# A change to a kernel

A Trainium2 kernel in Tile. Each change is traced through the code before it is run; then its result is given, and at the end why.

## The inputs

From the reference program:

~~~python
kernel_name = 'mk_adaln_ffn_d2_seqx_r8_e472f6'
~~~

The reference program's inputs, by name, type and shape:

~~~text
x: float32 [32, 128, 128]
cond_1024: float32 [32, 128]
L0_cond_gate_w: float32 [384, 4]
L0_cond_gate_b: float32 [4]
L0_cond_time_w: float32 [128, 8]
L0_cond_time_b: float32 [8]
L0_cond_ew1: float32 [4, 128, 512]
L0_cond_eb1: float32 [4, 512]
L0_cond_ew2: float32 [4, 512, 128]
L0_cond_eb2: float32 [4, 128]
L0_cond_sw1: float32 [128, 512]
L0_cond_sb1: float32 [512]
L0_cond_sw2: float32 [512, 128]
L0_cond_sb2: float32 [128]
L0_ffn_w_router: float32 [128, 8]
L0_ffn_w_gating: float32 [128, 8]
L0_ffn_w_gate: float32 [8, 128, 512]
L0_ffn_w_up: float32 [8, 128, 512]
L0_ffn_w_down: float32 [8, 512, 128]
L1_cond_W_router: float32 [8, 256]
L1_cond_router_bias: float32 [8]
L1_cond_s_w1: float32 [2, 256, 128]
L1_cond_s_w3: float32 [2, 256, 128]
L1_cond_s_w2: float32 [2, 128, 256]
L1_cond_r_w1: float32 [8, 128, 128]
L1_cond_r_w2: float32 [8, 128, 128]
L1_ffn_U1: float32 [128, 32]
L1_ffn_V1: float32 [32, 512]
L1_ffn_b1: float32 [512]
L1_ffn_U2: float32 [512, 32]
L1_ffn_V2: float32 [32, 128]
L1_ffn_b2: float32 [128]
~~~

## The kernel

This version passes the check below.

~~~python
from contextlib import ExitStack
import numpy as np
import concourse.bass as bass
import concourse.tile as tile
from concourse import mybir
from concourse._compat import with_exitstack
F32 = mybir.dt.float32
I32 = mybir.dt.int32
AF = mybir.ActivationFunctionType
ALU = mybir.AluOpType
AX = mybir.AxisListType
P = 128
B, S, D = 32, 128, 128
BB = 4
TB = BB * S
NB = B // BB
SB = 4
NS = NB // SB
NT = B * S // P
H = 512
NC = H // P
E0, EF, E1 = 4, 8, 8
NHEAD = S // 3
NPROP = S - 2 * NHEAD
ORDER = np.r_[0:NHEAD, 2 * NHEAD : S, NHEAD : 2 * NHEAD]
NO_WRIST = (0, NHEAD + NPROP)
NO_HEAD = (NHEAD, S)
EXPERTS = (0, 3, 1, 2)
SEEN = ((0, S), (0, S), NO_WRIST, NO_HEAD)
NFULL = 2
NSEEN = NHEAD + NPROP
NPAIR = B
LEAST = NPAIR - E0 // 2
NSLOT = 2 * NPAIR + E0
PAIR = (("w1", H), ("w2", NC * D), ("eb1", NC), ("eb2", 1))
COLS = (
    ("sb1", NC), ("sb2", 1), ("b1", NC), ("b2", 1),
    ("gate_w", 3 * E0), ("cond", B), ("time_w", 2 * E0), ("wr", 32), ("r1x", 32), ("r1t", E1),
    ("u1", 32), ("u2", NC * 32),
    ("slot", NSLOT), ("odd", B // 2), ("earlier", B), ("batch", 1),
)
COLS32 = (("v1", H), ("v2", D))
ROWS = (("gate_b", E0), ("time_b", 2 * E0), ("rbias", E1))
def columns(cols):
    out, at = {}, 0
    for name, n in cols:
        out[name] = slice(at, at + n)
        at += n
    return out, at
AT, NCOLS = columns(COLS)
AT32, NCOLS32 = columns(COLS32)
ATROW, NROW = columns(ROWS)
ATP, NPCOLS = columns(PAIR)
@with_exitstack
def adaln_ffn(
    ctx: ExitStack, tc: tile.TileContext, x, packed, packed32, row, eye,
    experts, sw1, sw2, w_gate, w_up, w_down, s_w1, s_w3, s_w2, r_w1, r_w2, out,
):
    nc = tc.nc
    V = nc.vector
    cpool = ctx.enter_context(tc.tile_pool(name="const", bufs=1))
    wpool = ctx.enter_context(tc.tile_pool(name="weights", bufs=1))
    apool = ctx.enter_context(tc.tile_pool(name="acts", bufs=1))
    work = ctx.enter_context(tc.tile_pool(name="work", bufs=2))
    dram = ctx.enter_context(tc.tile_pool(name="dram", bufs=1, space=bass.MemoryType.DRAM))
    psum = ctx.enter_context(tc.tile_pool(name="psum", bufs=1, space=bass.MemoryType.PSUM))
    NM, NY = 6, 2
    banks = psum.tile([P, NM + NY, TB], F32, tag="banks", name="banks", bufs=1)
    taken = {"mm": 0, "y": 0}
    def mm_tile(name):
        taken["mm"] += 1
        return banks[:, (taken["mm"] - 1) % NM, :]
    def y_tile(name):
        taken["y"] += 1
        return banks[:, NM + (taken["y"] - 1) % NY, :]
    def mm_banks(n):
        at = -(-taken["mm"] // 2) * 2
        if at % NM + n > NM:
            at = -(-at // NM) * NM
        taken["mm"] = at + n
        return banks[:, at % NM : at % NM + n, :]
    def const(shape, name, dtype=F32):
        return cpool.tile(shape, dtype, tag=name, name=name)
    xall = apool.tile([P, NB * TB + NHEAD], F32, tag="x", name="xall")
    c0all = apool.tile([P, NB * TB + NHEAD], F32, tag="c", name="c0all")
    V.memset(c0all[:, : TB // 2], 1.0)
    for _ in range(4):
        nc.tensor.matmul(
            banks[:, NM + 1, : TB // 2], lhsT=c0all[:, :P], rhs=c0all[:, : TB // 2], start=True, stop=True
        )
    par = const([P, NCOLS], "par")
    par32 = const([P, NCOLS32], "par32")
    rows = const([P, NROW], "rows")
    sw1_t = wpool.tile([P, H], F32, tag="sw1", name="sw1_t")
    sw2_t = wpool.tile([P, NC, D], F32, tag="sw2", name="sw2_t")
    wg_t = wpool.tile([P, EF, H], F32, tag="wg", name="wg_t")
    wu_t = wpool.tile([P, EF, H], F32, tag="wu", name="wu_t")
    wd_t = wpool.tile([P, EF, NC, D], F32, tag="wd", name="wd_t")
    xT = [xall[:, b * TB : (b + 1) * TB] for b in range(NB)]
    c0T = [c0all[:, b * TB : (b + 1) * TB] for b in range(NB)]
    ident = const([P, P], "ident")
    half, rest_w = slice(0, TB // 2), slice(P, H)
    nc.scalar.dma_start(out=sw1_t[:, :P], in_=sw1[:, :P])
    nc.sync.dma_start(out=xT[0][:, half], in_=x[0][:, half])
    half = slice(TB // 2, TB)
    nc.scalar.dma_start(out=xT[0][:, half], in_=x[0][:, half])
    nc.sync.dma_start(out=sw1_t[:, rest_w], in_=sw1[:, rest_w])
    nc.scalar.dma_start(out=par, in_=packed)
    nc.sync.dma_start(out=xT[1], in_=x[1])
    nc.sync.dma_start(out=sw2_t, in_=sw2.rearrange("(c p) d -> p c d", p=P))
    for blk in range(2, NB):
        nc.sync.dma_start(out=xT[blk], in_=x[blk])
    nc.sync.dma_start(out=rows, in_=row.partition_broadcast(P))
    nc.sync.dma_start(out=ident, in_=eye)
    for e in range(EF):
        nc.sync.dma_start(out=wg_t[:, e, :], in_=w_gate[e])
        nc.sync.dma_start(out=wu_t[:, e, :], in_=w_up[e])
        nc.sync.dma_start(out=wd_t[:, e, :, :], in_=w_down[e].rearrange("(c p) d -> p c d", p=P))
    for j in range(SB):
        nc.sync.dma_start(out=par32[32 * j : 32 * (j + 1), :], in_=packed32)
    downs_t = [work.tile([P, TB], F32, tag="fin", name=f"downs{i}", bufs=4) for i in range(3)]
    for to, w in zip(downs_t, (s_w2, r_w2[: E1 // 2], r_w2[E1 // 2 :])):
        n = w.shape[0]
        nc.sync.dma_start(out=to.rearrange("p (e f) -> p e f", e=n), in_=w.rearrange("e d f -> d e f"))
    def col(name, i=0, n=1):
        return par[:, AT[name].start + i : AT[name].start + i + n]
    ones = const([B, P], "ones")
    nc.gpsimd.memset(ones, 1.0)
    tri = const([P, E1, E1], "tri")
    nc.gpsimd.memset(tri, 0.0)
    for e in range(1, E1):
        nc.gpsimd.memset(tri[:, e, :e], 1.0)
    tri0 = const([P, E0, E0], "tri0")
    nc.gpsimd.memset(tri0, 0.0)
    for e in range(E0):
        for j in range(E0):
            if EXPERTS[j] < EXPERTS[e]:
                nc.gpsimd.memset(tri0[:, e, j : j + 1], 1.0)
    def batches(t):
        return t.rearrange("p (b t) -> p b t", b=BB)
    def top2(scores, n, T, E, tag, tri):
        shape = [n, T, E, E]
        gt = work.tile(shape, F32, tag=f"gt{tag}", name=f"gt{tag}", bufs=1)
        eq = work.tile(shape, F32, tag=f"eq{tag}", name=f"eq{tag}", bufs=1)
        others = scores.unsqueeze(2).to_broadcast(shape)
        own = scores.unsqueeze(3).to_broadcast(shape)
        before = tri[:n, :E, :E].unsqueeze(1).to_broadcast(shape)
        V.tensor_tensor(gt, others, own, ALU.is_gt)
        V.tensor_tensor(eq, others, own, ALU.is_equal)
        V.tensor_tensor(eq, eq, before, ALU.mult)
        V.tensor_tensor(gt, gt, eq, ALU.add)
        rank = work.tile([n, T, E], F32, tag=f"rank{tag}", name=f"rank{tag}")
        V.tensor_reduce(rank, gt, AX.X, ALU.add)
        mask = work.tile([n, T, E], F32, tag=f"mask{tag}", name=f"mask{tag}")
        V.tensor_scalar(mask, rank, 1.5, None, ALU.is_lt)
        return mask
    def pipelined(units, up, down, after=None):
        held = up(*units[0])
        for i, unit in enumerate(units):
            nxt = up(*units[i + 1]) if i + 1 < len(units) else None
            down(*unit, held)
            if after is not None:
                after(*unit)
            held = nxt
    cT = par[:, AT["cond"]]
    sT = const([P, B], "sT")
    nc.scalar.activation(sT, cT, AF.Silu)
    full, hp, wp, head, prop, wrist = (const([P, B], n) for n in ("full", "hp", "wp", "hd", "pr", "wr"))
    def sums(blk):
        xb = batches(xT[blk])
        at = slice(blk * BB, (blk + 1) * BB)
        lo = 0
        for to, n in ((head, NHEAD), (prop, NPROP), (wrist, NHEAD)):
            V.tensor_reduce(to[:, at], xb[:, :, lo : lo + n], AX.X, ALU.add)
            lo += n
    between = {}
    def before(*point):
        for do in between.pop(point, ()):
            do()
    def by_columns(ps, w, x, n):
        for at in range(0, P, n):
            own = slice(at, at + n)
            mm = nc.tensor.matmul(ps[own, :], lhsT=w[:, own], rhs=x, start=True, stop=True)
            if n < 64:
                tc.keep_in_program_order(mm)
    fold = const([P, 4 + E1, 32], "fold")
    def fold_ahead():
        ps = mm_tile("foldT_ps")
        for i, w in enumerate(downs_t):
            tc.keep_in_program_order(
                nc.tensor.matmul(ps[32 * i : 32 * (i + 1), :], lhsT=par[:, AT["u1"]], rhs=w, start=True, stop=True)
            )
        t = work.tile([P, 2, TB], F32, tag="gT", name="foldT")[:96, 0, :]
        V.tensor_copy(t, ps[:96, :])
        held["foldT"] = t
    def fold_down():
        t = held.pop("foldT")
        ps = mm_tile("fold_ps")
        for k in range(4):
            nc.tensor.transpose(ps[:, k * P : k * P + 96], t[:, k * P : (k + 1) * P], ident[:96, :96])
        back = ps.rearrange("p (k n) -> p k n", k=4)
        V.tensor_scalar(fold[:, :4, :], back[:, :, :32], 0.125, None, ALU.mult)
        for i in (1, 2):
            V.tensor_scalar(
                fold[:, 4 * i : 4 * (i + 1), :], back[:, :, 32 * i : 32 * (i + 1)], 0.25, None, ALU.mult
            )
    FIRST = NB - 3
    def shared_up(blk):
        h = work.tile([P, NC, TB], F32, tag="h", name=f"hs0_{blk}", bufs=3)
        ps = [mm_tile(f"us_{blk}_{c}") for c in range(NC)]
        for c in range(NC):
            before("up", "s", blk, c)
            nc.tensor.matmul(ps[c], lhsT=sw1_t[:, c * P : (c + 1) * P], rhs=xT[blk], start=True, stop=True)
            nc.scalar.activation(h[:, c, :], ps[c], AF.Gelu_apprx_tanh, bias=col("sb1", c))
        if blk < 2:
            for b in range(4 * blk, 4 * blk + 4):
                sums(b)
        return h
    def shared_down(blk, h):
        y = y_tile(f"ys_{blk}")
        for c in range(NC):
            before("down", "s", blk, c)
            nc.tensor.matmul(y, lhsT=sw2_t[:, c, :], rhs=h[:, c, :], start=(c == 0), stop=(c == NC - 1))
        if blk >= FIRST:
            V.scalar_tensor_tensor(c0T[blk], y, col("sb2"), c0T[blk], ALU.add, ALU.add)
        else:
            V.tensor_scalar(c0T[blk], y, col("sb2"), None, ALU.add)
    gl = const([B, 1, E0], "gl")
    gl2 = gl.rearrange("p o e -> p (o e)")
    tsb = const([B, E1], "tsb")
    def cond_gates():
        V.tensor_tensor(hp, head, prop, ALU.add)
        V.tensor_tensor(wp, wrist, prop, ALU.add)
        V.tensor_tensor(full, hp, wrist, ALU.add)
        V.tensor_scalar(full, full, 1.0 / S, None, ALU.mult)
        V.tensor_scalar(hp, hp, 1.0 / float(NSEEN), None, ALU.mult)
        V.tensor_scalar(wp, wp, 1.0 / float(NSEEN), None, ALU.mult)
        gps = mm_tile("gate_ps")
        for i, agg in enumerate((full, hp, wp)):
            nc.tensor.matmul(
                gps[:B, :E0], lhsT=agg, rhs=col("gate_w", i * E0, E0), start=(i == 0), stop=(i == 2)
            )
        mps = mm_tile("mod_ps")
        nc.tensor.matmul(mps[:B, : 2 * E0], lhsT=sT, rhs=col("time_w", 0, 2 * E0), start=True, stop=True)
        tps = mm_tile("t_ps")
        nc.tensor.matmul(tps[:B, :E1], lhsT=cT, rhs=col("r1t", 0, E1), start=True, stop=True)
        V.tensor_copy(tsb, tps[:B, :E1])
        mod = const([B, 2 * E0], "mod")
        stat = const([B, 4], "stat")
        V.tensor_tensor(gl2, gps[:B, :E0], rows[:B, ATROW["gate_b"]], ALU.add)
        V.tensor_tensor(mod, mps[:B, : 2 * E0], rows[:B, ATROW["time_b"]], ALU.add)
        V.tensor_scalar(mod[:, :E0], mod[:, :E0], 1.0, None, ALU.add)
        V.tensor_tensor(gl2, gl2, mod[:, :E0], ALU.mult)
        V.tensor_tensor(gl2, gl2, mod[:, E0:], ALU.add)
        V.tensor_reduce(stat[:, 0:1], gl2, AX.X, ALU.max)
        V.tensor_scalar(gl2, gl2, stat[:, 0:1], None, ALU.subtract)
        nc.scalar.activation(gl2, gl2, AF.Exp)
        V.tensor_reduce(stat[:, 1:2], gl2, AX.X, ALU.add)
        V.reciprocal(stat[:, 2:3], stat[:, 1:2])
        V.tensor_scalar(gl2, gl2, stat[:, 2:3], None, ALU.mult)
        chosen = top2(gl, B, 1, E0, "c", tri0)
        V.tensor_tensor(gl, gl, chosen, ALU.mult)
        V.tensor_reduce(stat[:, 3:4], gl2, AX.X, ALU.add)
        V.tensor_scalar(stat[:, 3:4], stat[:, 3:4], 1e-08, None, ALU.add)
        V.reciprocal(stat[:, 2:3], stat[:, 3:4])
        V.tensor_scalar(gl2, gl2, stat[:, 2:3], None, ALU.mult)
        held["chosen"] = chosen.rearrange("p o e -> p (o e)")
    gate_of = const([P, NSLOT], "gate_of")
    batch_at = const([1, NSLOT], "batch_at", I32)
    expert_at = const([1, NPAIR], "expert_at", I32)
    numbers = const([1, 2 + E0], "numbers", I32)
    slot_sums = const([B, 2 * NSLOT + NPAIR + 2 + E0], "slot_sums")
    def schedule():
        chosen = held["chosen"]
        ps = mm_tile("order_ps")
        earlier = par[:B, AT["earlier"]]
        nc.tensor.matmul(ps[:B, :E0], lhsT=earlier, rhs=chosen, start=True, stop=True)
        nc.tensor.matmul(ps[:B, E0 : 2 * E0], lhsT=ones[:, :B], rhs=chosen, start=True, stop=True)
        n = const([B, 2 * E0], "n")
        pos = const([B, E0], "pos")
        odd = const([B, E0, B // 2], "odd")
        V.tensor_copy(n, ps[:B, : 2 * E0])
        total = n[:, E0:]
        shape = [B, E0, B // 2]
        V.tensor_tensor(
            odd, total.unsqueeze(2).to_broadcast(shape),
            par[:B, AT["odd"]].unsqueeze(1).to_broadcast(shape), ALU.is_equal,
        )
        sums = slot_sums
        counts = sums[:, 2 * NSLOT + NPAIR :]
        odds = counts[:, 2:]
        V.tensor_reduce(odds, odd, AX.X, ALU.add)
        V.tensor_tensor(total, total, odds, ALU.subtract)
        shape = [B, E0, E0]
        off = const(shape, "off")
        V.tensor_tensor(off, tri[:B, :E0, :E0], total.unsqueeze(1).to_broadcast(shape), ALU.mult)
        V.tensor_reduce(pos, off, AX.X, ALU.add)
        V.tensor_tensor(pos, pos, n[:, :E0], ALU.add)
        alone = const([B, 2 * E0], "alone")
        V.tensor_tensor(alone[:, :E0], n[:, :E0], total, ALU.is_ge)
        V.tensor_tensor(alone[:, E0:], par[:B, AT["slot"]][:, 2 * NPAIR :], pos, ALU.subtract)
        V.tensor_tensor(alone[:, E0:], alone[:, E0:], alone[:, :E0], ALU.mult)
        V.tensor_tensor(pos, pos, alone[:, E0:], ALU.add)
        shape = [B, E0, NSLOT]
        at = work.tile(shape, F32, tag="gtr", name="at", bufs=1)
        part = work.tile(shape, F32, tag="eqr", name="part", bufs=1)
        V.tensor_tensor(
            at, pos.unsqueeze(2).to_broadcast(shape),
            par[:B, AT["slot"]].unsqueeze(1).to_broadcast(shape), ALU.is_equal,
        )
        V.tensor_tensor(at, at, chosen.unsqueeze(2).to_broadcast(shape), ALU.mult)
        V.tensor_tensor(part, at, gl2.unsqueeze(2).to_broadcast(shape), ALU.mult)
        V.tensor_reduce(sums[:, :NSLOT], part.rearrange("p e s -> p s e"), AX.X, ALU.add)
        V.tensor_reduce(sums[:, NSLOT : 2 * NSLOT], at.rearrange("p e s -> p s e"), AX.X, ALU.add)
        starts = sums[:, NSLOT : 2 * NSLOT]
        V.tensor_scalar(starts, starts, par[:B, AT["batch"]], None, ALU.mult)
        V.scalar_tensor_tensor(starts, at[:, E0 - 1, :], float(NO_HEAD[0]), starts, ALU.mult, ALU.add)
        first = at[:, :, : 2 * NPAIR].rearrange("p e (q t) -> p e t q", t=2)[:, :, 0, :]
        pairs = sums[:, 2 * NSLOT : 2 * NSLOT + NPAIR]
        V.tensor_scalar(pairs, first[:, 1, :], float(P), None, ALU.mult)
        for e in range(2, E0):
            V.scalar_tensor_tensor(pairs, first[:, e, :], float(e * P), pairs, ALU.mult, ALU.add)
        V.tensor_reduce(counts[:, 0:1], total[:, :NFULL], AX.X, ALU.add)
        V.tensor_reduce(counts[:, 1:2], total, AX.X, ALU.add)
        V.tensor_scalar(counts[:, :2], counts[:, :2], 0.5, None, ALU.mult)
    def spread_slots():
        ps = mm_tile("slots_ps")
        n = slot_sums.shape[-1]
        nc.tensor.matmul(ps[:, :n], lhsT=ones, rhs=slot_sums, start=True, stop=True)
        V.tensor_copy(batch_at, ps[:1, NSLOT : 2 * NSLOT])
        V.tensor_copy(expert_at, ps[:1, 2 * NSLOT : 2 * NSLOT + NPAIR])
        V.tensor_scalar(numbers, ps[:1, 2 * NSLOT + NPAIR : n], 1.0 / B, None, ALU.mult)
        V.tensor_copy(gate_of, ps[:, :NSLOT])
        E = mybir.EngineType
        engines = (E.PE, E.Activation, E.DVE)
        batch["full"], batch["pairs"], *batch["alone"] = registers(numbers, 0, engines, NPAIR, 2 + E0)
        for i in range(NW - 1):
            fetch(i)
        for q in UNITS[:AHEAD]:
            gather(q)
    tl = const([P, B, E1], "tl")
    def spread_times():
        diag = work.tile([B, B, E1], F32, tag="pT", name="diag", bufs=1)
        V.tensor_tensor(
            diag, tsb.unsqueeze(1).to_broadcast([B, B, E1]),
            ident[:B, :B].unsqueeze(2).to_broadcast([B, B, E1]), ALU.mult,
        )
        ps = mm_tile("tl_ps")
        n = B * E1
        nc.tensor.matmul(ps[:, :n], lhsT=ones, rhs=diag.rearrange("p a b -> p (a b)"), start=True, stop=True)
        V.tensor_copy(tl.rearrange("p a b -> p (a b)"), ps[:, :n])
    def registers(of, i, engines, top, n=4):
        return nc.values_load_multi_w_load_instructions(
            of[:, i : i + n], engines=engines, min_val=0, max_val=top,
            skip_runtime_bounds_check_because="sums of 0/1 times constants, within bounds by construction",
        )[1]
    weights, slots, batch = {}, {}, {}
    UNITS = list(range(NPAIR))
    for e in reversed(range(E0)):
        UNITS.insert((e + 1) * LEAST // (E0 + 1), NPAIR + e)
    def fetch(i):
        q = UNITS[i]
        i %= NW
        if i < 4:
            w = wpool.tile([P, NPCOLS], F32, tag=f"w{i}", name=f"w_{q}")
        else:
            w = work.tile([P, NPCOLS], F32, tag="bsum", name=f"w_{q}", bufs=2)
        if q < NPAIR:
            if q % 4 == 0:
                batch["e"] = registers(expert_at, q, [mybir.EngineType.SP], (E0 - 1) * P)
            of = bass.ds(batch["e"][q % 4], P)
        else:
            of = slice((q - NPAIR) * P, (q - NPAIR + 1) * P)
        nc.sync.dma_start(out=w, in_=experts[of, :])
        weights[q] = w
    def gather(q):
        first = 2 * q if q < NPAIR else NPAIR + q
        batch[q] = registers(
            batch_at, first, [mybir.EngineType.DVE], (B - 1) * S + NO_HEAD[0], slots_of(q)
        )
        x = work.tile([P, 2, S], F32, tag="bc", name=f"x_{q}", bufs=4)
        for i, at in enumerate(batch[q]):
            V.tensor_copy(x[:, i, :], xall[:, bass.ds(at, S)])
        slots[q] = x
    def slots_of(q):
        return 2 if q < NPAIR else 1
    NW = 6
    AHEAD = 2
    def sized(q, step):
        if q < NPAIR:
            with tc.If(batch["full"] > q) as cond:
                step(2, S)
            with cond.Else():
                step(2, NSEEN)
        else:
            e = q - NPAIR
            with tc.If(batch["alone"][e] > 0):
                step(1, S if e < NFULL else NSEEN)
    def up_of(q, h, ps):
        w, x = weights[q], slots.pop(q)
        def step(m, n):
            for c in range(NC):
                w1 = w[:, ATP["w1"]][:, c * P : (c + 1) * P]
                nc.tensor.matmul(ps[c][:, :m, :n], lhsT=w1, rhs=x[:, :m, :n], start=True, stop=True)
            for c in range(NC):
                bias = w[:, ATP["eb1"]][:, c : c + 1]
                nc.scalar.activation(h[:, c, :m, :n], ps[c][:, :m, :n], AF.Gelu_apprx_tanh, bias=bias)
        return step
    def down_of(q, h, y, t):
        w = weights.pop(q)
        def step(m, n):
            for c in range(NC):
                w2 = w[:, ATP["w2"]][:, c * D : (c + 1) * D]
                nc.tensor.matmul(
                    y[:, :m, :n], lhsT=w2, rhs=h[:, c, :m, :n], start=(c == 0), stop=(c == NC - 1)
                )
            V.tensor_scalar(t[:, :m, :n], y[:, :m, :n], w[:, ATP["eb2"]], None, ALU.add)
            for i, at in enumerate(batch[q]):
                acc = c0all[:, bass.ds(at, n)]
                s = 2 * q + i if q < NPAIR else NPAIR + q
                V.scalar_tensor_tensor(acc, t[:, i, :n], gate_of[:, s : s + 1], acc, ALU.mult, ALU.add)
        return step
    def by_slot(t):
        return t[:, : 2 * S].rearrange("p (s t) -> p s t", s=2)
    def unit_up(q):
        i = UNITS.index(q)
        if i + NW - 1 < len(UNITS):
            fetch(i + NW - 1)
        for ahead in UNITS[i + AHEAD : i + AHEAD + 1]:
            gather(ahead)
        h = work.tile([P, NC, 2, S], F32, tag="h", name=f"h0_{q}", bufs=3)
        sized(q, up_of(q, h, [by_slot(mm_tile(f"u_{q}_{c}")) for c in range(NC)]))
        return h
    def unit_down(q, h):
        y = by_slot(y_tile(f"y0_{q}"))
        t = work.tile([P, 2, S], F32, tag="tmp", name=f"t0_{q}", bufs=3)
        sized(q, down_of(q, h, y, t))
    def more_pairs():
        h = work.tile([P, NC, 2, S], F32, tag="h", name="h0_more", bufs=3)
        t = work.tile([P, 2, S], F32, tag="tmp", name="t0_more", bufs=3)
        ps = [by_slot(mm_tile(f"u_more_{c}")) for c in range(NC)]
        y = by_slot(y_tile("y0_more"))
        def pair(q):
            up, down = up_of(q, h, ps), down_of(q, h, y, t)
            def both(m, n):
                up(m, n)
                down(m, n)
            sized(q, both)
        with tc.If(batch["pairs"] > LEAST):
            pair(LEAST)
            with tc.If(batch["pairs"] > LEAST + 1):
                pair(LEAST + 1)
    lg = const([P, NT, 2 * EF], "lg")
    def logits_ahead(name, w, src, sb):
        ps = mm_tile(f"{name}_ps{sb}")
        for j in range(SB):
            nc.tensor.matmul(ps[32 * j : 32 * (j + 1), :], lhsT=w, rhs=src[SB * sb + j], start=True, stop=True)
        t = work.tile([P, TB], F32, tag="lgT", name=f"{name}T{sb}", bufs=1)
        V.tensor_copy(t, ps)
        held[name, sb] = t
    def logits(name, w, src, sb):
        if (name, sb) not in held:
            logits_ahead(name, w, src, sb)
        t = held.pop((name, sb))
        back = mm_tile(f"{name}_b{sb}")
        for b in range(BB):
            nc.tensor.transpose(back[:, b * P : (b + 1) * P], t[:, b * S : (b + 1) * S], ident)
        return back.rearrange("p (b j r) -> p j b r", b=BB, j=SB)
    def of_sb(t, sb):
        return t[:, sb * SB * BB : (sb + 1) * SB * BB, :]
    def split(t):
        return t.rearrange("p (j b) e -> p j b e", b=BB)
    def gates_to_dram(kind, sb):
        gates, name = held.pop((kind, sb)), f"{kind}g{sb}"
        ps = mm_tile(f"{name}_ps")
        nc.tensor.transpose(ps[:, :P], gates.rearrange("p e b -> p (e b)"), ident)
        t = work.tile([P, P], F32, tag="gsb", name=f"{name}_sb", bufs=1)
        V.tensor_copy(t, ps[:, :P])
        d = dram.tile([P, P], F32, tag=name, name=name)
        nc.sync.dma_start(out=d, in_=t)
        in_dram[kind, sb] = d.rearrange("(e b) t -> e (b t)", e=E1)
    def ffn_logits(sb):
        l = of_sb(lg, sb)
        V.tensor_copy(split(l), logits("lg", par[:, AT["wr"]], c0T, sb)[:, :, :, : 2 * EF])
        n = SB * BB
        groups = l.rearrange("p t (g e) -> p (t g) e", g=2)
        mx = work.tile([P, 2 * n], F32, tag="mx", name=f"mx{sb}", bufs=1)
        V.tensor_reduce(mx, groups, AX.X, ALU.max)
        V.tensor_tensor(groups, groups, mx.unsqueeze(2).to_broadcast([P, 2 * n, EF]), ALU.subtract)
        V.tensor_scalar(l[:, :, EF:], l[:, :, EF:], 10.0, None, ALU.mult)
    def ffn_gates(sb):
        l = of_sb(lg, sb)
        n = SB * BB
        groups = l.rearrange("p t (g e) -> p (t g) e", g=2)
        shape = [P, 2 * n, EF]
        mx = work.tile([P, 2 * n], F32, tag="mx", name=f"sm{sb}", bufs=1)
        cw = work.tile([P, n, EF], F32, tag="cw", name=f"cw{sb}", bufs=1)
        cwT = work.tile([P, EF, n], F32, tag="cwT", name=f"cwT{sb}", bufs=1)
        nc.scalar.activation(l, l, AF.Exp)
        V.tensor_reduce(mx, groups, AX.X, ALU.add)
        V.reciprocal(mx, mx)
        V.tensor_tensor(groups, groups, mx.unsqueeze(2).to_broadcast(shape), ALU.mult)
        V.tensor_tensor(cw, l[:, :, :EF], l[:, :, EF:], ALU.mult)
        V.tensor_reduce(mx[:, :n], cw, AX.X, ALU.add)
        V.tensor_scalar(mx[:, :n], mx[:, :n], 1e-09, None, ALU.add)
        V.reciprocal(mx[:, :n], mx[:, :n])
        V.tensor_tensor(
            cwT.rearrange("p e b -> p b e"), cw, mx[:, :n].unsqueeze(2).to_broadcast([P, n, EF]), ALU.mult
        )
        held["f", sb] = cwT
    def fetch_rows(blk):
        sb, j = divmod(blk, SB)
        t = work.tile([P, 2, TB], F32, tag="gT", name=f"fgT{blk}")
        rows = in_dram["f", sb].rearrange("(g k) t -> k g t", g=2)
        for k in range(4):
            nc.sync.dma_start(
                out=t[32 * k : 32 * k + 1, :, :], in_=rows[k : k + 1, :, j * TB : (j + 1) * TB]
            )
        return t
    held, in_dram, fgates = {}, {}, {}
    def first_rows():
        gates_to_dram("f", 0)
        fgates[0] = fetch_rows(0)
    between.update({
        ("up", "s", FIRST, 2): [more_pairs],
        ("up", "s", 2, 2): [cond_gates],
        ("up", "s", 3, 0): [schedule],
        ("up", "s", 4, 0): [spread_slots],
        ("down", "s", 3, 1): [spread_times],
        ("up", "s", FIRST + 1, 2): [lambda: logits_ahead("lg", par[:, AT["wr"]], c0T, 0), fold_ahead],
        ("down", "s", FIRST, 0): [lambda: ffn_logits(0), fold_down],
        ("down", "s", FIRST, 3): [lambda: ffn_gates(0)],
        ("down", "s", FIRST + 1, 0): [first_rows],
    })
    nc.gpsimd.memset(c0all[:, FIRST * TB :], 0.0)
    nc.gpsimd.memset(xall[:, NB * TB :], 0.0)
    L0 = {"s": (shared_up, shared_down), "p": (unit_up, unit_down)}
    units = [("s", b) for b in range(FIRST)] + [("p", q) for q in UNITS[: LEAST - NPAIR]]
    units += [("s", b) for b in range(FIRST, NB)]
    pipelined(units, lambda k, i: L0[k][0](i), lambda k, i, h: L0[k][1](i, h))
    def spread(row, name):
        bc = work.tile([P, TB], F32, tag="bc", name=name, bufs=4)
        nc.gpsimd.partition_broadcast(bc, row)
        return bc
    def glu(ps_gate, ps_up, h, name):
        s = work.tile([P, TB], F32, tag="sg", name=name, bufs=4)
        silu = nc.scalar.activation(s, ps_gate, AF.Silu)
        V.tensor_tensor(h, s, ps_up, ALU.mult)
        return silu
    l1 = const([P, NT, E1], "l1")
    HALF = TB // 2
    a_sums = [wpool.tile([P, EF, 2, D // 2], F32, tag=f"w{i}", name=f"a_sum{i}") for i in range(3)]
    upper = slice(D // 2, D)
    lower = slice(0, D // 2)
    def a_quarters(e):
        w = wd_t[:, e]
        a11, a12, a21, a22 = (w[:, k, m] for m in (lower, upper) for k in (slice(0, 2), slice(2, 4)))
        s1, s2, s4 = (t[:, e] for t in a_sums)
        return a11, a12, a21, a22, s1, s2, s4
    def a_prepare(e):
        a11, a12, a21, a22, s1, s2, s4 = a_quarters(e)
        V.tensor_tensor(s1, a21, a22, ALU.add)
        V.tensor_tensor(s2, s1, a11, ALU.subtract)
        V.tensor_tensor(s4, a12, s2, ALU.subtract)
        V.tensor_tensor(a21, a11, a21, ALU.subtract)
    ffn_units = [(b, e) for b in range(NB) for e in range(EF)]
    gated, bcast, sums_of = {}, {}, {}
    def gate_ahead(i):
        if i < len(ffn_units):
            blk, e = ffn_units[i]
            g, k = divmod(e, 4)
            bcast[i] = spread(fgates[blk][32 * k : 32 * k + 1, g, :], f"fg_{blk}_{e}")
    def input_ahead(i):
        if i < len(ffn_units):
            blk, e = ffn_units[i]
            t = work.tile([P, TB], F32, tag="tmp", name=f"cg_{blk}_{e}", bufs=3)
            V.tensor_tensor(t, c0T[blk], bcast.pop(i), ALU.mult)
            gated[blk, e] = t
    def ffn_up(blk, e):
        i = blk * EF + e
        gate_ahead(i + 2)
        input_ahead(i + 1)
        h = work.tile([P, NC, TB], F32, tag="h", name=f"hf_{blk}_{e}", bufs=3)
        cg = gated.pop((blk, e))
        for c in range(NC):
            cs = slice(c * P, (c + 1) * P)
            g, u = mm_tile(f"g_{blk}_{e}_{c}"), mm_tile(f"u_{blk}_{e}_{c}")
            by_columns(g, wg_t[:, e, cs], c0T[blk], D // 2)
            by_columns(u, wu_t[:, e, cs], cg, D // 2)
            glu(g, u, h[:, c, :], f"sf_{blk}_{e}_{c}")
        b11, b12, b21, b22 = (h[:, k, n] for k in (slice(0, 2), slice(2, 4)) for n in (slice(0, HALF), slice(HALF, TB)))
        t = work.tile([P, 3, 2, HALF], F32, tag="bsum", name=f"t_{blk}_{e}", bufs=2)
        t2, t3, t4 = (t[:, j] for j in range(3))
        V.tensor_tensor(t3, b22, b12, ALU.subtract)
        V.tensor_tensor(b12, b12, b11, ALU.subtract)
        V.tensor_tensor(t2, b22, b12, ALU.subtract)
        V.tensor_tensor(t4, t2, b21, ALU.subtract)
        if blk == 0:
            a_prepare(e)
        if rest:
            rest.pop(0)()
        return b11, b12, b21, b22, t2, t3, t4
    def ffn_down(blk, e, b):
        if e == 0:
            sums_of[blk] = [y_tile(f"{n}_{blk}") for n in ("ya", "yb")]
        ya, yb = sums_of[blk]
        b11, t1, b21, b22, t2, t3, t4 = b
        a11, a12, s3, a22, s1, s2, s4 = a_quarters(e)
        m0, m1 = slice(0, HALF), slice(HALF, TB)
        def add(y, half, n, w, h, c, last):
            first = e == 0 and n == m0 and c == 0
            nc.tensor.matmul(
                y[half, n], lhsT=w[:, c, :], rhs=h[:, c, :], start=first, stop=(e == EF - 1 and last)
            )
        for y, n, low, up in ((ya, m0, (a11, b11), (s3, t3)), (ya, m1, (s2, t2), (a22, t4)), (yb, m0, (s1, t1), (s4, b22))):
            for c in range(2):
                add(y, lower, n, *low, c, n == m1 and c == 1)
                add(y, upper, n, *up, c, n == m1 and c == 1)
        add(yb, lower, m1, a12, b21, 0, True)
        add(yb, upper, m1, a12, b21, 1, True)
        if e == EF - 1:
            ffn_out(blk)
    def ffn_out(blk):
        ya, yb = sums_of.pop(blk)
        m0, m1 = slice(0, HALF), slice(HALF, TB)
        x = xT[blk]
        a = work.tile([P, TB], F32, tag="fin", name=f"ya_sb{blk}", bufs=4)
        b = work.tile([P, TB], F32, tag="fin", name=f"yb_sb{blk}", bufs=4)
        t = work.tile([P, TB], F32, tag="fin", name=f"yt_sb{blk}", bufs=4)
        nc.scalar.copy(a, ya)
        nc.scalar.copy(b[lower, :], yb[lower, :])
        nc.scalar.copy(t[lower, :], yb[upper, :])
        def common():
            V.tensor_tensor(a[lower, m1], a[lower, m1], a[lower, m0], ALU.add)
            V.tensor_tensor(b[lower, m0], b[lower, m0], a[lower, m1], ALU.add)
            nc.scalar.copy(t[upper, m0], a[lower, m1])
            nc.scalar.copy(t[upper, m1], b[lower, m0])
        def low():
            V.tensor_tensor(t[lower, m0], t[lower, m0], b[lower, m0], ALU.add)
            V.tensor_tensor(t[lower, m1], t[lower, m1], b[lower, m1], ALU.add)
            V.tensor_tensor(t[lower, m1], t[lower, m1], a[lower, m0], ALU.add)
            V.tensor_tensor(x[lower, m0], x[lower, m0], t[lower, m1], ALU.add)
            V.tensor_tensor(x[lower, m1], x[lower, m1], t[lower, m0], ALU.add)
        def high():
            V.tensor_tensor(a[upper, m1], a[upper, m0], a[upper, m1], ALU.subtract)
            V.tensor_tensor(t[upper, m0], t[upper, m0], a[upper, m1], ALU.add)
            V.tensor_tensor(t[upper, m1], t[upper, m1], a[upper, m0], ALU.add)
            V.tensor_tensor(x[upper, :], x[upper, :], t[upper, :], ALU.add)
        rest.extend([common, low, high])
    rest = []
    def l1_scores(sb):
        at = split(of_sb(l1, sb))
        V.tensor_tensor(at, logits("l1", par[:, AT["r1x"]], xT, sb)[:, :, :, :E1], split(of_sb(tl, sb)), ALU.add)
        sigmoid = nc.scalar.activation(of_sb(l1, sb), of_sb(l1, sb), AF.Sigmoid)
        if sb > 0:
            in_order(sigmoid)
    def after_ffn(blk, e):
        if (blk, e) == (0, 2):
            logits_ahead("lg", par[:, AT["wr"]], c0T, 1)
        if (blk, e) == (0, 3):
            ffn_logits(1)
            ffn_gates(1)
        if (blk, e) == (0, 5):
            gates_to_dram("f", 1)
        if e == 4 and blk + 1 < NB:
            fgates[blk + 1] = fetch_rows(blk + 1)
        if (blk, e) == (SB, 3):
            logits_ahead("l1", par[:, AT["r1x"]], xT, 0)
        if (blk, e) == (SB, 4):
            l1_scores(0)
        if (blk, e) == (SB, 6):
            route(0)
        if (blk, e) == (SB + 1, 0):
            gates_to_dram("r", 0)
    def route(sb):
        n = SB * BB
        s = of_sb(l1, sb)
        shape = [P, n, E1]
        sel = work.tile(shape, F32, tag="sel", name=f"sel{sb}", bufs=1)
        V.tensor_tensor(
            sel, s, rows[:, ATROW["rbias"]].unsqueeze(1).to_broadcast(shape), ALU.add
        )
        mask = top2(sel, P, n, E1, "r", tri)
        d = work.tile([P, 4, n], F32, tag="den", name=f"den{sb}", bufs=1)
        g1 = work.tile([P, E1, n], F32, tag="cwT", name=f"g1_{sb}", bufs=1)
        V.tensor_tensor(sel, s, mask, ALU.mult)
        V.tensor_reduce(d[:, 0, :], sel, AX.X, ALU.add)
        V.tensor_scalar(d[:, 1, :], d[:, 0, :], 1e-09, None, ALU.is_gt)
        V.tensor_scalar(d[:, 2, :], d[:, 0, :], 1e-09, None, ALU.add)
        V.reciprocal(d[:, 2, :], d[:, 2, :])
        V.tensor_tensor(d[:, 2, :], d[:, 2, :], d[:, 1, :], ALU.mult)
        V.tensor_scalar(d[:, 3, :], d[:, 1, :], -0.5, 0.5, ALU.mult, ALU.add)
        V.tensor_tensor(sel, sel, d[:, 2, :].unsqueeze(2).to_broadcast(shape), ALU.mult)
        V.tensor_tensor(mask, mask, d[:, 3, :].unsqueeze(2).to_broadcast(shape), ALU.mult)
        V.tensor_tensor(g1.rearrange("p e b -> p b e"), sel, mask, ALU.add)
        held["r", sb] = g1
    sws_t = [wpool.tile([P, 2, 2, P], F32, tag=f"sw{i + 1}", name=f"sws{i}") for i in range(2)]
    rw1_t = wpool.tile([P, E1, P], F32, tag="w3", name="rw1_t")
    for to, w in zip(sws_t, (s_w1, s_w3)):
        nc.sync.dma_start(out=to.rearrange("p e c f -> p e (c f)"), in_=w.rearrange("e d f -> d e f"))
    nc.sync.dma_start(out=rw1_t, in_=r_w1.rearrange("e d f -> d e f"))
    x1T = xT
    gate_ahead(0)
    gate_ahead(1)
    input_ahead(0)
    GROUPS = ((0, 4, TB), (4, 2, TB // 2), (6, 2, TB // 2))
    low_p, low_q_ps = {}, {}
    def in_order(inst):
        tc.keep_in_program_order(inst)
    tiny = const([1, 1], "tiny")
    def table(func):
        if held.get("table") != func:
            in_order(nc.scalar.activation(tiny, ones[:1, :1], func))
            held["table"] = func
    def blocks(group):
        first, n, _ = GROUPS[group]
        return range(first, first + n)
    def into(y, w, strips, first, last):
        for j, h in enumerate(strips):
            in_order(nc.tensor.matmul(y[32 * j : 32 * (j + 1)], lhsT=w, rhs=h, start=first, stop=last))
    def strips_of(h, group):
        n = GROUPS[group][2]
        return [h[:, b, at : at + n] for b in range(h.shape[1]) for at in range(0, TB, n)]
    def sh_up(group, k, of=None, h=None, later=None):
        e, c = divmod(k, 2)
        if h is None:
            h = work.tile([P, SB, TB], F32, tag="h", name=f"hs_{group}_{k}", bufs=3)
        for at, b in enumerate(blocks(group)):
            if of in (None, at):
                g, u = mm_tile(f"g1_{b}_{k}"), mm_tile(f"u1_{b}_{k}")
                by_columns(g, sws_t[0][:, e, c, :], x1T[b], 32)
                by_columns(u, sws_t[1][:, e, c, :], x1T[b], 32)
                def finish(g=g, u=u, at=at, b=b):
                    table(AF.Silu)
                    in_order(glu(g, u, h[:, at, :], f"s1_{b}_{k}"))
                finish() if later is None else later.append(finish)
        return h
    def sh_down(group, k, h):
        _, n, size = GROUPS[group]
        if k == 0:
            held["shared", group] = y_tile(f"p_ps{group}")[:, :size]
        y = held["shared", group]
        into(y, fold[:, k, :], strips_of(h[:, :n, :], group), k == 0, k == 3)
        if k == 3:
            low_p[group] = work.tile([P, 2, TB], F32, tag="gT", name=f"pT{group}")[:, 0, :size]
            V.tensor_copy(low_p[group], y)
    gates_t = [
        wpool.tile([P, E1, TB], F32, tag=tag, name=f"gates{sb}") for sb, tag in enumerate(("wg", "wu"))
    ]
    def gate_of_strips(e, group):
        if group == 0:
            return gates_t[0][:, e, :]
        return gates_t[1].rearrange("p e (g t) -> p e g t", g=2)[:, e, group - 1, :]
    def gate_rows(sb):
        rows = in_dram["r", sb]
        for group in (0,) if sb == 0 else (1, 2):
            n = GROUPS[group][2]
            for j in range(SB):
                at = (max(group, 1) - 1) * SB * n + j * n
                to = gates_t[sb][32 * j : 32 * (j + 1)]
                if group > 0:
                    to = to.rearrange("p e (g t) -> p e g t", g=2)[:, :, group - 1, :]
                nc.sync.dma_start(out=to, in_=rows[:, at : at + n].partition_broadcast(32))
    def experts_of(group, i):
        return (i,) if group == 0 else (2 * i, 2 * i + 1)
    def r_up(group, i, of=None, h=None, later=None):
        if h is None:
            h = work.tile([P, SB, TB], F32, tag="h", name=f"hr_{group}_{i}", bufs=3)
        pieces = [(e, b) for e in experts_of(group, i) for b in blocks(group)]
        for at, (e, b) in enumerate(pieces):
            if of is None or e == experts_of(group, i)[of]:
                ps = mm_tile(f"ur_{b}_{e}")
                by_columns(ps, rw1_t[:, e, :], x1T[b], 32)
                def finish(ps=ps, at=at):
                    table(AF.Gelu)
                    in_order(nc.scalar.activation(h[:, at, :], ps, AF.Gelu))
                finish() if later is None else later.append(finish)
        return h
    def r_down(group, i, h, of=None):
        _, n, size = GROUPS[group]
        for at, e in enumerate(experts_of(group, i)):
            if of not in (None, at):
                continue
            y = y_tile(f"py_{group}_{e}")[:, :size]
            into(y, fold[:, 2 * 2 + e, :], strips_of(h[:, at * n : (at + 1) * n, :], group), True, True)
            t = work.tile([P, TB], F32, tag="sg", name=f"pg_{group}_{e}", bufs=4)[:, :size]
            V.tensor_tensor(t, y, gate_of_strips(e, group), ALU.mult)
            V.tensor_tensor(low_p[group], low_p[group], t, ALU.add)
    def by_rows(ps, w, t, j, first=True):
        own = slice(32 * j, 32 * (j + 1))
        in_order(nc.tensor.matmul(ps, lhsT=par32[own, w], rhs=t[own, :], start=first, stop=True))
    def v1(c):
        at = AT32["v1"].start + c * P
        return slice(at, at + P)
    def low_gelu(h, ps, c):
        in_order(nc.scalar.activation(h, ps, AF.Gelu_apprx_tanh, bias=col("b1", c)))
    def low_up(group, c):
        table(AF.Gelu_apprx_tanh)
        h = work.tile([P, SB, TB], F32, tag="h", name=f"hl_{group}_{c}", bufs=3)
        for two in (slice(0, 2), slice(2, 4)):
            ps = mm_banks(2)
            for k in range(2):
                by_rows(ps[:, k, :], v1(c), low_p[group], two.start + k)
            low_gelu(h[:, two, :], ps, c)
        return h
    def low_up_two(group, c, ps):
        table(AF.Gelu_apprx_tanh)
        h = work.tile([P, SB, TB], F32, tag="h", name=f"hl_{group}_{c}", bufs=3)
        h = h.rearrange("p j (c t) -> p c j t", c=2)
        for k in range(2):
            for j in range(SB):
                by_rows(ps[:, j, k * HALF : (k + 1) * HALF], v1(c + k), low_p[group], j)
        for k in range(2):
            low_gelu(h[:, k], ps[:, :, k * HALF : (k + 1) * HALF], c + k)
        return h
    def low_down(group, c, h, q=None):
        n = GROUPS[group][2]
        if c == 0:
            low_q_ps[group] = (y_tile(f"q_ps{group}") if q is None else q)[:, :n]
        into(low_q_ps[group], col("u2", c * 32, 32), [h[:, j] for j in range(SB)], c == 0, c == NC - 1)
    def low_down_two(group, c, h, q=None):
        for k in range(2):
            low_down(group, c + k, h[:, k], q)
    def low_q(group):
        n = GROUPS[group][2]
        q = work.tile([P, TB], F32, tag="lgT", name=f"qT{group}", bufs=1)[:, :n]
        V.tensor_copy(q, low_q_ps[group])
        held["qT", group] = q
    def strip(group, j):
        first, n, size = GROUPS[group]
        b, half = divmod(j, SB // n)
        return first + b, slice(half * size, (half + 1) * size)
    def low_out(group):
        for j in range(SB):
            b, at = strip(group, j)
            ps = mm_tile(f"o_ps{group}_{j}")[:, : at.stop - at.start]
            by_rows(ps, AT32["v2"], held["qT", group], j)
            if at.start == 0:
                t = work.tile([P, TB], F32, tag="fin", name=f"fin{b}", bufs=4)
            V.scalar_tensor_tensor(t[:, at], ps, col("b2"), x1T[b][:, at], ALU.add, ALU.add)
            if at.stop == TB:
                nc.sync.dma_start(out=out[b], in_=t)
    def in_front_of_l1(unit):
        kind, at = unit[0], unit[1:]
        if kind == "f":
            after_ffn(*at)
        elif unit == ("s", 0, 0):
            gate_rows(0)
            while rest:
                rest.pop(0)()
        elif unit == ("s", 0, 1):
            logits_ahead("l1", par[:, AT["r1x"]], xT, 1)
        elif unit == ("s", 0, 2):
            table(AF.Sigmoid)
            l1_scores(1)
        elif unit == ("s", 0, 3):
            route(1)
        elif unit == ("r", 0, 1):
            gates_to_dram("r", 1)
            gate_rows(1)
    STAGES = {"f": (ffn_up, ffn_down), "s": (sh_up, sh_down), "r": (r_up, r_down)}
    units = [("f", blk, e) for blk, e in ffn_units]
    units += [("s", 0, k) for k in range(4)] + [("r", 0, e) for e in range(E1)]
    units += [("s", 1, 0)]
    h = STAGES["f"][0](*units[0][1:])
    for unit, after in zip(units, units[1:]):
        ahead = STAGES[after[0]][0](*after[1:])
        STAGES[unit[0]][1](*unit[1:], h)
        in_front_of_l1(unit)
        h = ahead
    for group in (1, 2):
        of = group - 1
        r = None
        def low_half(c, next_part, h):
            later = []
            if of == 0:
                l0 = low_up(of, c)
                sh_down(group, c + 1, h)
                part = next_part(0, None, later)
                l1 = low_up(of, c + 1)
                low_down(of, c, l0)
            else:
                l = low_up_two(of, c, mm_banks(SB))
                sh_down(group, c + 1, h)
                part = next_part(0, None, later)
                low_down_two(of, c, l)
            for finish in later:
                finish()
            if of == 0:
                taken["mm"] += 2
            next_part(1, part, None)
            if of == 0:
                low_down(of, c + 1, l1)
            return part
        h1 = sh_up(group, 1)
        sh_down(group, 0, h)
        h2 = low_half(0, lambda part, *t: sh_up(group, 2, part, *t), h1)
        h3 = sh_up(group, 3)
        sh_down(group, 2, h2)
        r = low_half(2, lambda part, *t: r_up(group, 0, part, *t), h3)
        low_q(of)
        for i in range(1, E1 // 2):
            ahead = r_up(group, i, 0)
            if i == E1 // 2 - 1 and group == 2:
                r_down(group, i - 1, r)
                r_up(group, i, 1, ahead)
                r_down(group, i, ahead, 0)
                r_down(group, i, ahead, 1)
            else:
                r_up(group, i, 1, ahead)
                r_down(group, i - 1, r)
            r = ahead
            if i == 1:
                low_out(of)
        if group == 1:
            h = sh_up(2, 0)
            r_down(group, E1 // 2 - 1, r)
    table(AF.Gelu_apprx_tanh)
    h0, h1 = (work.tile([P, SB, TB], F32, tag="h", name=f"hl_2_{c}", bufs=3) for c in (0, 2))
    h0, h1 = (h.rearrange("p j (c t) -> p c j t", c=2) for h in (h0, h1))
    lows = [(c, h, banks[:, b : b + SB, at : at + HALF]) for c, h, b, at in (
        (0, h0[:, 0], 0, 0), (1, h0[:, 1], 0, HALF), (2, h1[:, 0], SB, 0), (3, h1[:, 1], 0, 0)
    )]
    def last_up(c, _, ps):
        for j in range(SB):
            by_rows(ps[:, j, :], v1(c), low_p[2], j)
    for chunk in lows[:3]:
        last_up(*chunk)
    outs = [banks[:, b, at : at + HALF] for b, at in ((1, HALF), (2, HALF), (6, HALF), (7, HALF))]
    for j in (2, 3):
        b, at = strip(2, j)
        in_order(nc.tensor.matmul(outs[j], lhsT=ident, rhs=x1T[b][:, at], start=True, stop=False))
    for c, h, ps in lows[:2]:
        low_gelu(h, ps, c)
    last_up(*lows[3])
    for c, h, ps in lows[2:]:
        low_gelu(h, ps, c)
    for c, h, _ in lows:
        low_down(2, c, h, banks[:, SB, HALF:])
    low_q(2)
    fins = [work.tile([P, TB], F32, tag="fin", name=f"fin{b}", bufs=4) for b in blocks(2)]
    for j, ps in enumerate(outs):
        by_rows(ps, AT32["v2"], held["qT", 2], j, first=j < 2)
    for j, ps in enumerate(outs):
        b, at = strip(2, j)
        t = fins[j // 2][:, at]
        if j < 2:
            V.scalar_tensor_tensor(t, ps, col("b2"), x1T[b][:, at], ALU.add, ALU.add)
        else:
            in_order(nc.scalar.activation(t, ps, AF.Identity, bias=col("b2")))
    for j in (0, 2, 1, 3):
        b, at = strip(2, j)
        queue = nc.scalar if j == 3 else nc.sync
        queue.dma_start(out=out[b][:, at], in_=fins[j // 2][:, at])
def kernel(**inputs):
    import concourse.bacc as bacc
    from concourse.bass_utils import run_bass_kernel_spmd
    a = {k: np.asarray(v) for k, v in inputs.items()}
    def by_partition(v):
        return v.reshape(-1, P).T
    def to_32(v):
        return np.pad(v, ((0, 0), (0, 32 - v.shape[1])))
    r_t = a["L1_cond_W_router"].T
    order = list(EXPERTS)
    parts = {
        "sb1": by_partition(a["L0_cond_sb1"]),
        "sb2": by_partition(a["L0_cond_sb2"]),
        "b1": by_partition(a["L1_ffn_b1"]),
        "b2": by_partition(a["L1_ffn_b2"]),
        "gate_w": a["L0_cond_gate_w"].reshape(3, P, E0)[:, :, order].transpose(1, 0, 2).reshape(P, 3 * E0),
        "cond": a["cond_1024"].T,
        "time_w": a["L0_cond_time_w"].reshape(P, 2, E0)[:, :, order].reshape(P, 2 * E0),
        "wr": to_32(np.concatenate([a["L0_ffn_w_router"], a["L0_ffn_w_gating"]], axis=1)),
        "r1x": to_32(r_t[:D]),
        "r1t": r_t[D:],
        "u1": a["L1_ffn_U1"],
        "u2": a["L1_ffn_U2"].reshape(NC, P, 32).transpose(1, 0, 2).reshape(P, NC * 32),
    }
    f = np.float32
    parts["slot"] = np.tile(np.arange(NSLOT, dtype=f), (P, 1))
    parts["odd"] = np.tile(np.arange(1, B, 2, dtype=f), (P, 1))
    parts["earlier"] = np.pad(np.triu(np.ones((B, B), f), 1), ((0, P - B), (0, 0)))
    parts["batch"] = np.arange(P, dtype=f)[:, None] * S
    pair = {
        "w1": a["L0_cond_ew1"][order],
        "w2": a["L0_cond_ew2"][order].reshape(E0, NC, P, D).transpose(0, 2, 1, 3).reshape(E0, P, NC * D),
        "eb1": a["L0_cond_eb1"][order].reshape(E0, NC, P).transpose(0, 2, 1),
        "eb2": a["L0_cond_eb2"][order][:, :, None],
    }
    parts32 = {"v1": a["L1_ffn_V1"], "v2": a["L1_ffn_V2"]}
    partsrow = {
        "gate_b": a["L0_cond_gate_b"][order],
        "time_b": a["L0_cond_time_b"].reshape(2, E0)[:, order].reshape(2 * E0),
        "rbias": a["L1_cond_router_bias"],
    }
    ins = {
        "x": a["x"][:, ORDER].reshape(NB, BB, S, D).transpose(0, 3, 1, 2).reshape(NB, D, TB),
        "packed": np.concatenate([parts[n] for n, _ in COLS], axis=1),
        "packed32": np.concatenate([parts32[n] for n, _ in COLS32], axis=1),
        "row": np.concatenate([partsrow[n] for n, _ in ROWS]),
        "eye": np.eye(P, dtype=np.float32),
        "experts": np.concatenate([pair[n] for n, _ in PAIR], axis=2).reshape(E0 * P, NPCOLS),
        "sw1": a["L0_cond_sw1"],
        "sw2": a["L0_cond_sw2"],
        "w_gate": a["L0_ffn_w_gate"],
        "w_up": a["L0_ffn_w_up"],
        "w_down": a["L0_ffn_w_down"],
        "s_w1": a["L1_cond_s_w1"].transpose(0, 2, 1),
        "s_w3": a["L1_cond_s_w3"].transpose(0, 2, 1),
        "s_w2": a["L1_cond_s_w2"],
        "r_w1": a["L1_cond_r_w1"].transpose(0, 2, 1),
        "r_w2": a["L1_cond_r_w2"],
    }
    nc = bacc.Bacc("TRN2", target_bir_lowering=False, num_devices=1)
    arrays, args = {}, []
    for name, v in ins.items():
        v = np.ascontiguousarray(v)
        arrays[f"in_{name}"] = v
        args.append(
            nc.dram_tensor(f"in_{name}", v.shape, mybir.dt.from_np(v.dtype), kind="ExternalInput").ap()
        )
    args.append(nc.dram_tensor("out_0", (NB, D, TB), F32, kind="ExternalOutput").ap())
    with tile.TileContext(nc) as tc:
        adaln_ffn(tc, *args)
    r = run_bass_kernel_spmd(nc, [arrays], core_ids=[0])
    y = r.results[0]["out_0"].reshape(NB, D, BB, S).transpose(0, 2, 3, 1).reshape(B, S, D)
    return np.ascontiguousarray(y[:, np.argsort(ORDER)])
~~~

## The check

Each version is built for the chip and then run in the instruction-level simulator with its race detector on. The run must end, and the outputs must be finite and agree with the reference within bounds. A version can fail by a data race, a semaphore race, a deadlock, NaN or inf, wrong values, a read of memory that it has not written, or a refusal by the build. The simulator fills memory that was never written with NaN and refuses most reads of bytes that still belong to an earlier tile. Tile gives a tile its slot at its first write; tiles of one tag take their slots in the order in which the code first writes them, while other ready work may be reordered; a deadlock over slots is found when the kernel is built.

## Change 1, to the kernel above

~~~diff
--- before.py
+++ after.py
@@ -476,6 +476,10 @@
         nc.tensor.transpose(ps[:, :P], gates.rearrange("p e b -> p (e b)"), ident)
         t = work.tile([P, P], F32, tag="gsb", name=f"{name}_sb", bufs=1)
         V.tensor_copy(t, ps[:, :P])
+        if (kind, sb) == ("f", 0):
+            held["first row"] = work.tile([1, TB], F32, tag="first", name="first_row", bufs=1)
+            for b in range(BB):
+                nc.sync.dma_start(out=held["first row"][:, b * P : (b + 1) * P], in_=t[b : b + 1, :])
         d = dram.tile([P, P], F32, tag=name, name=name)
         nc.sync.dma_start(out=d, in_=t)
         in_dram[kind, sb] = d.rearrange("(e b) t -> e (b t)", e=E1)
@@ -569,7 +573,8 @@
         if i < len(ffn_units):
             blk, e = ffn_units[i]
             g, k = divmod(e, 4)
-            bcast[i] = spread(fgates[blk][32 * k : 32 * k + 1, g, :], f"fg_{blk}_{e}")
+            row = held["first row"] if i == 0 else fgates[blk][32 * k : 32 * k + 1, g, :]
+            bcast[i] = spread(row, f"fg_{blk}_{e}")
     def input_ahead(i):
         if i < len(ffn_units):
             blk, e = ffn_units[i]
~~~

### Trace

1. Hunk 1, in `gates_to_dram`: for `("f", 0)` only, a new tile `[1, TB]` F32, pool `work`, new tag `first`, bufs=1, stored as `held["first row"]`; four DMAs on the sync queue copy `t[b : b + 1, :]` (partition b, 128 floats) to columns `b*P:(b+1)*P` of partition 0. Hunk 2, in `gate_ahead`: for i == 0 the row given to `spread` is `held["first row"]` instead of `fgates[0][0:1, 0, :]`.

2. Does the new row hold the same numbers? `gates` is `cwT`, `[P, EF, n]` with n = SB*BB = 16, flattened as "p (e b)", so column e*16 + b. After the transpose, partition e*16 + b of `t` holds the 128 token gates of expert e, batch b of superblock 0. Old path: `d.rearrange("(e b) t -> e (b t)", e=E1)` gives row e of 16*128 = 2048 values. `fetch_rows(0)` has sb=0, j=0; "(g k) t -> k g t" with g=2 puts e = g*4 + k; k=0, g=0 is expert 0, columns 0:512, which are batches 0..3, tokens 0..127. New path: partitions 0..3 of `t`, laid at 0, 128, 256, 384. b=0 goes to 0:128, b=1 to 128:256, b=3 to 384:512. The values are identical.

3. Is e=0, blk=0 the unit at i == 0? `ffn_units` starts `(0, 0)`, so `divmod(0, 4)` is (0, 0), row `fgates[0][0:1, 0, :]`. The replaced row matches the one worked out in step 2.

4. Who writes `held["first row"]` before it is read, and under which dict? `held, in_dram, fgates = {}, {}, {}` is executed before `between.update`, and `first_rows` runs from `before("down", "s", FIRST + 1, 0)` inside `pipelined`. `gate_ahead(0)` is called after `pipelined` returns, so the entry exists. Inside `pipelined` a local `held` shadows the name, but `gates_to_dram` is nested in `adaln_ffn` and uses the outer dict. The key "first row" is a string; other keys are tuples or "foldT", "chosen", "table", so there is no clash. `kind, sb` are parameters. The `("r", 0)` and `("f", 1)` calls skip the branch.

5. Shapes: `held["first row"]` is a tile `[1, 512]`, passed unsliced as the input of `nc.gpsimd.partition_broadcast(bc, row)`; the old operand was an AP of `[1, 512]`. Are bare tiles accepted? In the same call `bc` is a bare tile, and `V.tensor_copy(t, ps)` passes tiles. The source starts at partition 0, as the old `32*0` did. Both sit in SBUF, which the Trainium skill allows GpSimd to read.

6. DMA legality: source `[1, 128]`, destination `[1, 128]`, both F32, contiguous 512 B, on SP; no cast, no transpose. Partition starts 1, 2, 3 for a DMA source: these plain DMAs are not bound to quadrants. Each AP's dim 0 steps one row, in line with the skill's SBUF rule.

7. Ordering: `V.tensor_copy(t, ps[:, :P])` writes `t`, four DMAs read it, then `nc.sync.dma_start(out=d, in_=t)` reads it. Tag "gsb" has bufs=1, so the next `t` (f, 1) waits for the release, which depends on all accessors, new DMAs included. The four destinations are disjoint in one tile; the GpSimd read depends on all four writes by Tile's tracking. As the skill says for DMA, only the full count means landed, and Tile gives those waits.

8. Does the tag "first" lock anything? One allocation with one slot, released after its single reader `spread`; nothing waits for that slot. The `bc` tile for i=0 is unchanged: tag "bc", bufs=4, formerly x_q tiles; order of first writes is as before. `fgates[0]` is still written by `fetch_rows(0)` and still read for e=1..7, so tag "gT" rotation (2 slots) keeps its readers and release order.

9. Space: does 2 KiB fit? Per-partition floats: x and c 2*(4096+42)=8276; sw1, sw2 512+512; wg, wu, wd 3*4096=12288; par: 4+1+4+1+12+32+8+32+32+8+32+128+68+16+32+1=411; par32 640; rows 20.
Weights w0..w3: NPCOLS 512+512+4+1=1029, so 4116.

10. Rest, floats: consts ident 128, ones 128, tri 64, tri0 16, seven of 32 = 224, fold 384, tl 256, lg 512, l1 256, gate_of 68, batch_at 68, expert_at 32, slot_sums 174, small ones about 180. Work: h 3*2048=6144, fin 4*512, bc 2048, tmp 1536, sg 2048, gT 2048, bsum 2*1029, lgT 512, gsb 128, pT 256, mx 32, cw 128, cwT 128, gtr/eqr 1024 each (P,16,8,8), ranks and masks about 530, sel 128, den 64. Sum: 26775 for step 9, about 2490 consts, about 21900 work: near 51150 floats, 204600 B. Against about 208 KiB about 8 KiB stays free; 2048 B more fits, padding of small tiles considered.

11. Nothing fails on the lines printed. The riskiest access is the GpSimd read of the row filled by four DMAs, closed by Tile's tracking of tile writes; the narrow space margin is second. The forecast is a pass.

Verdict before the run: it passes the check (chance of passing: 84 in 100).

### Result

The version passed the check. It also gave the right result on a Trainium2 chip.

## Why change 1 passed

A near version was refused by the build:

~~~text
ValueError: I-2021: neuron-cc cannot compile the DMA traced at kernel.py:528. Its source access pattern on fg0_sb_2018 is [[1, 1], [32, 16], [1, 32]] ([step, count] in elements, after Bass reshaped it to match the other side), starting at element 0. Dim 0 has a step of 1, but dim 0 on SB visits partitions, which are 128 elements apart in this tensor. To stay inside one partition, make that partition dim 0 with a count of 1 and put the steps in later dims, for example tile[p : p + 1, :].rearrange("o (a b) -> o a b", b=...). To visit several partitions, step a multiple of 128 elements, or issue one DMA for each step of dim 0.
[cut]
~~~

From that version to this one:

~~~diff
--- before.py
+++ after.py
@@ -478,5 +478,7 @@
         V.tensor_copy(t, ps[:, :P])
         if (kind, sb) == ("f", 0):
-            fgates[0] = first_rows(t)
+            held["first row"] = work.tile([1, TB], F32, tag="first", name="first_row", bufs=1)
+            for b in range(BB):
+                nc.sync.dma_start(out=held["first row"][:, b * P : (b + 1) * P], in_=t[b : b + 1, :])
         d = dram.tile([P, P], F32, tag=name, name=name)
         nc.sync.dma_start(out=d, in_=t)
@@ -521,11 +523,7 @@
         return t
     held, in_dram, fgates = {}, {}, {}
-    def first_rows(gates):
-        t = work.tile([P, 2, TB], F32, tag="gT", name="fgT0")
-        for e in range(EF):
-            g, k = divmod(e, 4)
-            row = t[32 * k : 32 * k + 1, g, :].rearrange("o (b t) -> o b t", b=BB)
-            nc.sync.dma_start(out=row, in_=gates[e * SB * BB : e * SB * BB + BB, :].unsqueeze(0))
-        return t
+    def first_rows():
+        gates_to_dram("f", 0)
+        fgates[0] = fetch_rows(0)
     between.update({
         ("up", "s", FIRST, 2): [more_pairs],
@@ -537,5 +535,5 @@
         ("down", "s", FIRST, 0): [lambda: ffn_logits(0), fold_down],
         ("down", "s", FIRST, 3): [lambda: ffn_gates(0)],
-        ("down", "s", FIRST + 1, 0): [lambda: gates_to_dram("f", 0)],
+        ("down", "s", FIRST + 1, 0): [first_rows],
     })
     nc.gpsimd.memset(c0all[:, FIRST * TB :], 0.0)
@@ -576,5 +574,6 @@
             blk, e = ffn_units[i]
             g, k = divmod(e, 4)
-            bcast[i] = spread(fgates[blk][32 * k : 32 * k + 1, g, :], f"fg_{blk}_{e}")
+            row = held["first row"] if i == 0 else fgates[blk][32 * k : 32 * k + 1, g, :]
+            bcast[i] = spread(row, f"fg_{blk}_{e}")
     def input_ahead(i):
         if i < len(ffn_units):
~~~

The riskiest place is the gather of four partitions of `t` into one partition. Expert 0's gates for block 0 sit on partitions 0 to 3 of `t`, 128 floats each, and must become 512 floats on partition 0.

The new source `t[b : b + 1, :]` takes one partition per DMA in dim 0, and its later dim stays inside the 128-element row. The destination columns `b * P : (b + 1) * P` keep the order that `d.rearrange("(e b) t -> e (b t)", e=E1)` gave. Tile's tracking of tile accesses makes the broadcast wait for all four writes.

The near version issued one DMA per expert from `gates[e * SB * BB : e * SB * BB + BB, :].unsqueeze(0)`. `unsqueeze(0)` puts a size-1 dim in front, so the partitions fall into later dims. The build refused it with a source pattern of `[[1, 1], [32, 16], [1, 32]]`: dim 0 steps 1 where partitions are 128 elements apart, and the later dims cover 16 * 32 = 512 elements, four rows.

The deciding rule is in the message and in the Trainium skill's SBUF and DMA pages: partitions come from dim 0 alone. The loop over `b` follows the message's own advice of one DMA per step.

The trace in hindsight. The forecast was right. Step 6 decided it, with dim 0 of each new DMA stepping one row; step 2 settled the order of values.

Step 10 is false at "bsum 2*1029": the later tile of that tag, `[P, 3, 2, HALF]`, has 3 * 2 * 256 = 1536 floats, so the tag takes 3072. That makes "about 21900" of work about 22,910 floats and "near 51150 floats, 204600 B" about 52,160 floats, near 208,700 B. The "small ones about 180" come to 131 floats, which is too little to matter. "about 8 KiB stays free" is therefore about 4 KiB before the new 2 KiB tile. It still fits, and the passing build confirms that.

Step 5's second example is wrong: in `V.tensor_copy(t, ps)` only the output `t` is a bare tile, since `mm_tile` returns a slice of `banks`. Whether a bare tile is accepted as the broadcast's input, argued by analogy in step 5, is settled by the run.

To carry over. When a DMA gathers several SBUF partitions into one row, check that dim 0 of the SBUF source still steps whole partitions, or that each partition has its own DMA; a leading size-1 dim pushes the partitions into later dims. For space, size a shared tag by its largest tile.
